# A change to a kernel

A Trainium2 kernel in raw Bass. Each change is traced through the code before it is run; then its result is given, and at the end why.

## The inputs

From the reference program:

~~~python
kernel_name = 'mk_macaron_d1_jaxref_r2_a7ff87'
~~~

The reference program's inputs, by name, type and shape:

~~~text
L0_attn_x: float32 [1, 4096, 1024]
L0_attn_W_in: float32 [2048, 1024]
L0_attn_conv_w: float32 [1024, 4]
L0_attn_conv_b: float32 [1024]
L0_attn_W_xproj: float32 [96, 1024]
L0_attn_W_dt: float32 [1024, 64]
L0_attn_b_dt: float32 [1024]
L0_attn_A_log: float32 [1024, 16]
L0_attn_Dskip: float32 [1024]
L0_attn_W_out: float32 [1024, 1024]
L0_ffn_weight: float32 [1024, 1024]
L0_ffn_bias: float32 [1024]
~~~

## The kernel

This version passes the check below. Parts that the changes do not touch are left out, as marked.

~~~python
from contextlib import ExitStack
import concourse.bass as bass
from concourse import mybir
ALU = mybir.AluOpType
ACT = mybir.ActivationFunctionType
AX_X = mybir.AxisListType.X
# ... lines 7 to 12 stand in the diff
L, D = 4096, 1024
NS = 16
R = 64
G = D // P
HALF = 512
T1 = 512
C1 = L // T1
TT1 = T1 // P
T2 = 256
C2 = L // T2
TT2 = T2 // P
# ... lines 24 to 31 left out
def wait(eng, sem, count):
    if isinstance(count, int) and count <= 0:
        return
    eng.wait_ge(sem, count)
# ... lines 36 to 39 left out
def row_stats(dve, nc, row, stats, mv, vn, idle, chain, ready, read, k):
    for h in range(2):
        ins = nc.vector.bn_stats(stats[:, 6 * h:6 * h + 6], row[:, h * HALF:(h + 1) * HALF])
    ins.then_inc(chain, 1)
# ... lines 44 to 47 left out
    wait(dve, read, k)
    nc.vector.tensor_scalar(vn[:, 0:1], mv[:, 1:2], EPS, 1.0 / (XS * XS), ALU.add, ALU.mult)
    nc.vector.tensor_scalar(vn[:, 1:2], mv[:, 0:1], -1.0, None, ALU.mult).then_inc(ready, 1)
def row_scale(pool, nc, vn, minus_half, sn, ready, chain, done, used, k):
    wait(pool, ready, k + 1)
    wait(pool, used, k)
    nc.gpsimd.tensor_tensor(sn[:, 0:1], vn[:, 0:1], minus_half, ALU.pow).then_inc(chain, 1)
    wait(pool, chain, k + 1)
    nc.gpsimd.tensor_tensor(sn[:, 1:2], vn[:, 1:2], sn[:, 0:1], ALU.mult).then_inc(done, 1)
def first_pass(nc, sem, ins, tern, wu_all, consts, neg_a, ident, split_dram, dram):
    with ExitStack() as ctx:
# ... lines 59 to 65 stand in the diff
        dt_b = sb("dt_b", [P, G])
        dskip = sb("dskip", [P, D])
        wu = [wu_all[:, 0], wu_all[:, 1]]
        xin = [sb(f"xin{i}", [P, D]) for i in range(2)]
        x1 = [sb(f"x1_{i}", [P, D]) for i in range(2)]
        xn = [sb(f"xn{i}", [P, D]) for i in range(2)]
        xt = sb("xt", [P, 2, G, P], F16)
        xz = [sb(f"xz{i}", [P, 2, 2, G, T2], F16) for i in range(2)]
        up = [sb(f"up{i}", [P, T1 + 3]) for i in range(2)]
        acc = [sb(f"acc{i}", [P, T1]) for i in range(2)]
        halo = sb("halo", [P, G, 3])
        u = [sb(f"u{i}", [P, G, T1]) for i in range(2)]
        late = sb("late", [P, 4 * 2 * T1])
        y0 = [late[:, i * 2 * T1:(i + 1) * 2 * T1].rearrange("p (t n) -> p t n", t=TT1) for i in range(2)]
        rel = [late[:, (4 + i) * T1:(5 + i) * T1] for i in range(2)]
        ex = [late[:, (6 + i) * T1:(7 + i) * T1] for i in range(2)]
        w_parts = [late[:, i * 4 * T1:(i + 1) * 4 * T1].bitcast(F16).rearrange("p (a k m) -> p a k m", a=2, k=2)
                   for i in range(2)]
        late2 = sb("late2", [P, 4 * T1])
# ... lines 85 to 90 stand in the diff
        res = sb("res", [P, T1])
        dt = [sb(f"dt{i}", [P, T1]) for i in range(2)]
        small = sb("small1", [P, 64])
        part = sb("part", [P, 4, 4])
        whole = sb("whole", [P, 4, 2])
        tmp = sb("tmp", [P, 4, 4])
        stats = [small[:, 0:12], small[:, 12:24]]
        mv = [small[:, 24:26], small[:, 26:28]]
        vn = [small[:, 28:30], small[:, 30:32]]
        sn = [small[:, 32:34], small[:, 34:36]]
        minus_half = consts["minus_half"]
# ... lines 102 to 107 left out
        const_loaded, const_done = sem("const_loaded1"), sem("const_done1")
# ... lines 109 to 125 left out
        ffn_full = sem("ffn_full")
        xz_stored = [sem(f"xz_stored{i}") for i in range(2)]
        u_full, up_done, conv_chain, conv_done = sem("u_full"), sem("up_done"), sem("conv_chain"), sem("conv_done")
        silu_done = sem("silu_done")
        s_full = [sem(f"s_full{i}") for i in range(2)]
        s_free = [sem(f"s_free{i}") for i in range(2)]
        y0_stored = [sem(f"y0_stored{i}") for i in range(2)]
        b_stored, ct_stored = sem("b_stored"), sem("ct_stored")
        hb_stored = sem("half_bias_stored")
        abs_done, exp_done, ln_done = sem("abs_done"), sem("exp_done"), sem("ln_done")
# ... lines 136 to 141 stand in the diff
        NU = len(units) // 2
        def last(k):
            return isinstance(k, int) and k + 1 >= L // P
# ... lines 145 to 154 stand in the diff
        def turned(k, f_on):
            if isinstance(k, int):
                return 0 < k <= L // P
            return f_on
        def had_u(i, j):
            before = i if j else i - 1
            return not isinstance(i, int) or 0 <= before < C1
        ITEMS, STAGES = 24, 3
        def w_items(i, j):
            if i > 0:
# ... lines 165 to 175 left out
        LAST, LPAR = C1 - 1, (C1 - 1) % 2
        last_rel = rel + [xin[0][:, 0:T1], xin[0][:, T1:2 * T1]]
        last_ex = ex + [xin[1][:, 0:T1], xin[1][:, T1:2 * T1]]
        last_lg = lg + [xn[0][:, 0:T1], xn[0][:, T1:2 * T1]]
        def beat_units(b, kinds):
            return [(v, *units[v]) for v in BEATS[b] if units[v][0] in kinds]
        def softplus_ring(d, g):
            if d == LAST:
# ... lines 184 to 186 left out
            if prologue:
                prologue()
            for j in range(TT1):
                step(-1, 1, j, True, False, False)
            for j in range(TT1):
                step(0, 0, j, True, True, False)
            for i in range(1, C1 - 1):
                for j in range(TT1):
                    step(i, i % 2, j, True, True, True)
            tail()
# ... lines 197 to 203 stand in the diff
                         (dt_b[:], ins["b_dt"].rearrange("(g p) -> p g", p=P)),
                         (dskip[:], ins["Dskip"].partition_broadcast(P)),
                         (neg_a[:], ins["A_log"].rearrange("(g p) n -> p g n", p=P))]
                def load_x(k, b, row):
                    wait_alone(sp, xn_done[0], k - 1)
                    wait_alone(sp, xb_done, k - 1)
                    sp.dma_start(xin[b][:], ins["x"][bass.ds(row, P), :]).then_inc(x_loaded[b], 16)
                sources = [ins["W_in"].rearrange("(k p) m -> p k m", p=P)[:, :, 0:D],
                           ins["W_in"].rearrange("(k p) m -> p k m", p=P)[:, :, D:2 * D],
                           ins["W_out"].rearrange("(k p) m -> p k m", p=P)]
# ... lines 214 to 226 left out
                        load_w(t + STAGES)
                load_x(0, 0, 0)
                for i in range(4):
                    sp.dma_start(ffn_stage[:, i * 2 * D:(i + 1) * 2 * D].rearrange("p (k m) -> p k m", k=2),
                                 ins["W_ffn"].rearrange("(k p) m -> p k m", p=P)[:, 2 * i:2 * i + 2, :]
                                 ).then_inc(ffn_loaded[i], 16)
                load_x(1, 1, P)
                with nc.allow_non_contiguous_dma(reason="small constants"):
                    for dst, src in loads:
                        sp.dma_start(dst, src).then_inc(const_loaded, 16)
                for t in range(STAGES):
                    load_w(t)
                def s_stores(d, j, phase):
                    for unit in s_units(j, phase, "xcy") + s_units_before(j, phase):
                        s_store(d, *unit)
                def s_store(d, v, kind, g):
                        if kind == "x":
                            wait_alone(sp, s_free[v % 2], d * NU + v // 2 + 1)
                            sp.dma_start(dram["b"][bass.ds(d * 2, 2)].rearrange("h n t -> n h t"),
                                         xdbl[R:R + NS, :].rearrange("n (h t) -> n h t", h=2)).then_inc(b_stored, 16)
                        if kind == "c":
                            wait_alone(sp, s_free[v % 2], d * NU + v // 2 + 1)
                            with nc.allow_non_contiguous_dma(reason="64 bytes a token"):
                                sp.dma_start(dram["ct"][bass.ds(d * T1, T1), :].rearrange("(t p) n -> p t n", p=P),
                                             ct[:]).then_inc(ct_stored, 16)
                        if kind == "y" and g % 2:
                            wait_alone(sp, s_free[v % 2], d * NU + v // 2 + 1)
                            sp.dma_start(dram["y0"][bass.ds(d * T1, T1), (g - 1) * P:(g + 1) * P].rearrange(
                                "(t p) n -> p t n", p=P), y0[g // 2 % 2]).then_inc(y0_stored[g // 2 % 2], 16)
                        if kind == "d":
                            wait_alone(sp, dt_done, d * G + g + 1)
# ... lines 258 to 268 left out
                def tail():
                    store_xz(LAST, LPAR)
                    for v, (kind, g) in enumerate(units):
                        s_store(LAST - 1, v, kind, g)
                    for v in (1, 2, 3, 7, 4, 6, 12, 8, 9, 11, 13, 17, 15, 16):
                        s_store(LAST, v, *units[v])
# ... lines 275 to 307 left out
            def _(pool):
# ... lines 309 to 320 left out
                def times_u(d, dpar, g):
                    q = d * G + g
                    wait(pool, dt_done, q + 1)
                    wait(pool, dt_stored[g % 2], (d * (G // 2) + g // 2) * 32)
                    nc.gpsimd.tensor_tensor(dtu[g % 2], dt[g % 2][:], u[dpar][:, g, :], ALU.mult).then_inc(dtu_done, 1)
                def s_work(d, dpar, j, phase):
                    for v, kind, g in s_units_before(j, phase):
                        times_u(d, dpar, g)
                def tail():
                    for d in (LAST - 1, LAST):
                        for g in range(G):
                            times_u(d, d % 2, g)
                def step(i, par, j, f_on, u_on, s_on):
# ... lines 334 to 350 left out
                    if s_on:
                        for phase in range(4):
                            s_work(i - 1, 1 - par, j, phase)
                drive(pool, step, prologue, tail)
            @block.scalar
            def _(act):
# ... lines 357 to 361 left out
                def high(n, k, dst, b):
                    wait(act, tr_full[n][b], k + 1)
                    nc.scalar.activation(dst, p_tr[b][:].rearrange("p (g t) -> p g t", g=4), ACT.Copy).then_inc(hi_done[n][b], 1)
                def u_work(i, g):
                    q = i * G + g
                    wait(act, u_full, q + 1)
                    wait(act, conv_done, q - 1)
                    nc.scalar.activation(up[g % 2][:, 3:3 + T1], p_u[g % 2][:], ACT.Copy,
                                         scale=consts["u_scale"]).then_inc(up_done, 1)
                def silu(i, par, g):
                    q = i * G + g
                    wait(act, conv_done, q + 1)
                    if g == 0:
# ... lines 375 to 380 stand in the diff
                        s_unit(d, *unit)
                def s_unit(d, v, kind, g):
                        if kind == "x":
                            wait(act, s_full[v % 2], d * NU + v // 2 + 1)
                            wait(act, b_stored, d * 16)
# ... lines 386 to 391 stand in the diff
                            softplus_ln(d, g)
                def relu_abs(d, v, g):
                    q = d * G + g
                    into, mag, _ = softplus_ring(d, g)
                    wait(act, s_full[v % 2], d * NU + v // 2 + 1)
                    wait(act, dt_done, q - 3 if d == LAST and g >= 4 else q - 1)
                    if d == 0:
                        act.wait_ge(w_item_done, ITEMS)
                        for b in range(2):
                            act.wait_ge(parts_stored[b], 16 * 4)
                    if d == LAST and g == 2:
# ... lines 403 to 406 left out
                    nc.scalar.activation(mag, p_s[v % 2][:], ACT.Abs, bias=dt_b[:, g:g + 1]).then_inc(s_free[v % 2], 1)
                def softplus_exp(d, v, g):
                    mag = softplus_ring(d, g)[1]
                    wait(act, s_free[v % 2], d * NU + v // 2 + 1)
# ... lines 411 to 415 left out
                def tail():
                    for b in range(2):
                        high(1, L // P - 1, xz[LPAR][:, 0, 1, 4 * b:4 * b + 4, P:2 * P], b)
                    u_work(LAST - 1, G - 1)
                    silu(LAST - 1, 1 - LPAR, G - 1)
                    for b in range(G):
                        u_work(LAST, b)
                        for unit in beat_units(b, "xd"):
                            s_unit(LAST - 1, *unit)
                        silu(LAST, LPAR, b)
                    s_unit(LAST, units.index(("x", 0)), "x", 0)
                    for g in range(0, G, 2):
                        pair = [(units.index(("d", g + k)), g + k) for k in range(2)]
                        for v, gg in pair:
                            relu_abs(LAST, v, gg)
                        for v, gg in pair:
                            softplus_exp(LAST, v, gg)
                        for v, gg in pair:
                            softplus_ln(LAST, gg)
                def prologue():
                    normalise(0, xin[0][:], 0)
                    for b in range(2):
                        high(0, 0, xt[:, 0, 4 * b:4 * b + 4, :], b)
                    for h in range(4):
                        act.wait_ge(tern_step, 1 + h)
# ... lines 441 to 447 stand in the diff
                        if split:
                            act.wait_ge(factor_done, m + 1)
                            act.wait_ge(w_loaded[t % 3], (t // 3 + 1) * 16)
                            if m:
                                wait(act, parts_stored[t % 2], 16 * (((m - 1) * 4 + q) // 2))
                            hi = w_parts[t % 2][:, 0] if m else wu[0][:, 2 * q:2 * q + 2, :]
                            nc.scalar.activation(hi, w_stage[t % 3].rearrange("p (k m) -> p k m", k=2), ACT.Copy,
                                                 scale=tmp[:, m, 2:3]).then_inc(w_hi_done, 1)
                def step(i, par, j, f_on, u_on, s_on):
                    k = (i + 1) * TT1 + j
# ... lines 458 to 477 left out
                        u_work(i, 2 * j)
                    if s_on:
                        s_work(i - 1, j, 1)
                    if f_on and not last(k):
                        wait(act, ffn_full, k * 2 + 2)
                        for b in range(2):
                            high(0, k + 1, xt[:, 0, 4 * b:4 * b + 4, :], b)
                    w_high(w_second(i, j))
                    if u_on:
                        silu(i, par, 2 * j)
# ... lines 488 to 493 stand in the diff
                        nc.scalar.mul(neg_a[:], neg_a[:], -1.0).then_inc(a_done, 1)
                        act.wait_ge(a_done, 2)
                drive(act, step, prologue, tail)
            @block.vector
            def _(dve):
                def low(n, k, src_hi, dst, b):
                    wait(dve, hi_done[n][b], k + 1)
                    nc.vector.tensor_tensor(dst, p_tr[b][:].rearrange("p (g t) -> p g t", g=4), src_hi,
                                            ALU.subtract).then_inc(tr_split[n][b], 1)
                def conv(i, g):
# ... lines 504 to 506 left out
                    wait(dve, conv_chain, q * 4 + 1)
                    wait(dve, up_done, q + 1)
                    wait(dve, silu_done, q - 1)
                    nc.vector.tensor_scalar(dst[:], src[:, 0:T1], conv_w[:, g, 0:1], conv_b[:, g:g + 1],
                                            ALU.mult, ALU.add).then_inc(conv_chain, 1)
                    for tap in (1, 2):
                        wait(dve, conv_chain, q * 4 + 1 + tap)
                        nc.vector.scalar_tensor_tensor(out=dst[:], in0=src[:, tap:tap + T1], scalar=conv_w[:, g, tap:tap + 1],
                                                       in1=dst[:], op0=ALU.mult, op1=ALU.add).then_inc(conv_chain, 1)
                    nc.vector.tensor_copy(halo[:, g, :], src[:, T1:T1 + 3])
                    wait(dve, conv_chain, q * 4 + 4)
# ... lines 518 to 524 stand in the diff
                    if kind == "c":
                        wait(dve, s_full[v % 2], d * NU + v // 2 + 1)
                        wait(dve, ct_stored, d * 16)
                        nc.vector.tensor_copy(ct[:], p_s[v % 2][:, 0:TT1 * P].rearrange(
                            "p (t n) -> p t n", t=TT1)[:, :, R + NS:R + 2 * NS]).then_inc(s_free[v % 2], 1)
                    if kind == "y":
                        wait(dve, s_full[v % 2], d * NU + v // 2 + 1)
                        wait(dve, y0_stored[g // 2 % 2], (d * 2 + g // 4) * 16)
                        if d == 0:
                            for b in range(2):
                                dve.wait_ge(parts_stored[b], 16 * 4)
                        nc.vector.tensor_tensor(y0[g // 2 % 2][:, :, (g % 2) * P:(g % 2 + 1) * P],
# ... lines 537 to 546 stand in the diff
                        wait(dve, ln_done, q + 1)
                        wait(dve, sp_chain, q * 3 + 2)
                        nc.vector.tensor_tensor(res[:], log, res[:], ALU.add).then_inc(sp_chain, 1)
                        wait(dve, sp_chain, q * 3 + 3)
                        wait(dve, dtu_done, q - 1)
                        wait(dve, dt_stored[g % 2], (d * (G // 2) + g // 2) * 32)
                        nc.vector.tensor_tensor(dt[g % 2][:], res[:], pos, ALU.add).then_inc(dt_done, 1)
                def tail():
                    for b in range(2):
                        hi, lo = (xz[LPAR][:, a, 1, 4 * b:4 * b + 4, P:2 * P] for a in range(2))
                        low(1, L // P - 1, hi, lo, b)
                    conv(LAST - 1, G - 1)
# ... lines 559 to 564 stand in the diff
                            for unit in beat_units(b, "cy"):
# ... lines 566 to 572 stand in the diff
                    steps[0] += 1
                    ins_.then_inc(w_small, 1)
                    dve.wait_ge(w_small, steps[0])
                def over_quarters(m, n, op):
                    link(nc.vector.tensor_reduce(whole[:, m, 0:1], part[:, m, 0:n], AX_X, op))
                    nc.vector.memset(small[:, 42:43], 0.0).then_inc(part_done, 1)
                def prologue():
                    nc.vector.memset(halo[:], 0.0)
                    dve.wait_ge(x_loaded[0], 16)
                    row_stats(dve, nc, xin[0], stats[0], mv[0], vn[0], small[:, 40:41], ln_chain[0], stats_ready[0], scale_ready[0], 0)
                    for h in range(4):
                        dve.wait_ge(ffn_loaded[h], 16)
                        ins_ = nc.vector.tensor_reduce(part[:, 3, h:h + 1], ffn_stage[:, h * 2 * D:(h + 1) * 2 * D], AX_X,
# ... lines 586 to 589 left out
                        low(0, 0, xt[:, 0, 4 * b:4 * b + 4, :], xt[:, 1, 4 * b:4 * b + 4, :], b)
                    dve.wait_ge(whole_done, 1)
                    link(nc.vector.tensor_scalar(tmp[:, 3, 0:1], whole[:, 3, 1:2], 1.0 / (D * D), None, ALU.mult))
                    link(nc.vector.tensor_scalar(tmp[:, 3, 1:2], tmp[:, 3, 0:1], EPS_FFN, None, ALU.add))
                    link(nc.vector.reciprocal(tmp[:, 3, 2:3], tmp[:, 3, 1:2]))
                    nc.vector.tensor_scalar(consts["ffn_scale"], tmp[:, 3, 0:1], 0.5 / XS, None, ALU.mult)
                    for h in range(5):
                        if h < 4:
                            w = ffn_stage[:, h * 2 * D:(h + 1) * 2 * D]
                            nc.vector.tensor_scalar(w, w, tmp[:, 3, 2:3], -1.0, ALU.mult, ALU.max).then_inc(tern_low, 1)
                        if h:
# ... lines 601 to 607 stand in the diff
                    link(nc.vector.tensor_scalar(tmp[:, m, 1:2].bitcast(I32), tmp[:, m, 0:1].bitcast(I32),
                                                 EXPONENT, None, ALU.bitwise_and))
                    link(nc.vector.reciprocal(tmp[:, m, 3:4], tmp[:, m, 1:2]))
                    if m == 0:
                        link(nc.vector.tensor_scalar(consts["u_scale"], tmp[:, 0, 1:2], 1.0 / (WS * XS), None, ALU.mult))
                    if m == 1:
                        link(nc.vector.tensor_scalar(consts["half_z"], tmp[:, 1, 1:2], 0.5 / (WS * XS), None, ALU.mult))
                    if m == 2:
                        link(nc.vector.tensor_scalar(consts["out_scale"], tmp[:, 2, 1:2], consts["half_z"], 1.0 / WS,
                                                     ALU.mult, ALU.mult))
                    nc.vector.tensor_scalar(tmp[:, m, 2:3], tmp[:, m, 3:4], WS, None, ALU.mult).then_inc(factor_done, 1)
                    dve.wait_ge(factor_done, m + 1)
                def w_work(items):
                    for t, m, q, split in items:
# ... lines 622 to 628 left out
                        else:
# ... lines 630 to 633 left out
                            nc.vector.scalar_tensor_tensor(out=lo, in0=w_stage[t % 3].rearrange("p (k m) -> p k m", k=2),
                                                           scalar=tmp[:, m, 2:3], in1=hi,
                                                           op0=ALU.mult, op1=ALU.subtract).then_inc(w_item_done, 1)
                def step(i, par, j, f_on, u_on, s_on):
# ... lines 638 to 662 left out
                    if s_on:
                        s_work(d, 1 - par, j, 0)
                    if u_on:
                        conv(i, 2 * j)
                    if s_on:
                        s_work(d, 1 - par, j, 1)
                    if f_on and not last(k):
                        for b in range(2):
                            low(0, k + 1, xt[:, 0, 4 * b:4 * b + 4, :], xt[:, 1, 4 * b:4 * b + 4, :], b)
                    w_work(w_second(i, j))
# ... lines 673 to 678 stand in the diff
                def turn(n, k):
                    wait(pe, xn_done[n], k + 1)
                    for b in range(2):
                        if n:
                            if not last(k):
                                wait(pe, tr_split[0][b], k + 2)
                        else:
                            wait(pe, tr_split[1][b], k - 1)
                        for q in range(4):
                            g = 4 * b + q
                            mm = nc.tensor.transpose(p_tr[b][:, q * P:(q + 1) * P], xn[n][:, g * P:(g + 1) * P], ident[:])
                        mm.then_inc(tr_full[n][b], 1)
                def ffn(k):
                    wait(pe, x1_done, k * 2)
                    for h in range(2):
                        for g in range(G):
# ... lines 695 to 698 left out
                            for a in range(2):
                                mm = nc.tensor.matmul(p_ffn[h][:], xt[:, a, g, :], tern[:, g, h * HALF:(h + 1) * HALF],
                                                      start=(g == 0 and a == 0), stop=(g == G - 1 and a == 1))
                        mm.then_inc(ffn_full, 1)
                def u_product(i, par, g):
                    wait(pe, up_done, i * G + g - 1)
                    n = 0
                    for kk in range(G):
                        for wa, xa in ((0, 0), (0, 1), (1, 0)):
                            mm = nc.tensor.matmul(p_u[g % 2][:].rearrange("p (h t) -> p h t", h=2),
                                                  wu[wa][:, kk, g * P:(g + 1) * P], xz[par][:, xa, :, kk, :],
                                                  start=(n == 0), stop=(n == 3 * G - 1))
                            n += 1
                    mm.then_inc(u_full, 1)
                def s_work(d, dpar, j, phase):
                    for unit in s_units(j, phase):
                        s_unit(d, dpar, *unit)
                def s_unit(d, dpar, v, kind, g):
                        wait(pe, s_free[v % 2], d * NU + v // 2)
# ... lines 718 to 724 stand in the diff
                                                      start=(q == 0), stop=(q == G - 1))
                        if kind == "y":
                            wait(pe, silu_done, d * G + g + 1)
                            for t in range(TT1):
                                mm = nc.tensor.transpose(ps[:, t * P:(t + 1) * P], u[dpar][:, g, t * P:(t + 1) * P], ident[:])
                        if kind == "c":
                            wait(pe, s_free[x_bank], d * NU + x_nth)
                            for t in range(TT1):
# ... lines 733 to 740 stand in the diff
                    pe.wait_ge(ident_step, 3)
                    turn(0, 0)
                def tail():
                    turn(1, L // P - 1)
                    s_unit(LAST - 1, 1 - LPAR, 0, "y", 0)
                    for b in range(2):
                        wait(pe, tr_split[1][b], L // P)
                    for b in range(G):
                        u_product(LAST, LPAR, b)
                        for unit in beat_units(b, "xycd")[0 if b else 1:]:
                            s_unit(LAST - 1, 1 - LPAR, *unit)
                    for v, (kind, g) in enumerate(units):
                        s_unit(LAST, LPAR, v, kind, g)
# ... lines 754 to 778 left out
def second_pass(nc, sem, ins, tern, consts, neg_a, ident, split_dram, dram, out):
    with ExitStack() as ctx:
        def sb(name, shape, dt=F32):
            return ctx.enter_context(nc.sbuf_tensor(name, shape, dt))
        wz = sb("wz", [P, 2, G, D], F16)
        wo = sb("wo", [P, 2, G, D], F16)
# ... lines 785 to 796 left out
        y = [[sb(f"y{i}{t}", [P, D]) for t in range(TT2)] for i in range(2)]
        xz = sb("xz_2", [P, 2, G, T2], F16)
        x1 = [sb(f"x1_2{t}", [P, D]) for t in range(TT2)]
# ... lines 800 to 802 left out
        xn = sb("xn_2", [P, D])
        y2 = sb("y2", [P, D])
        part = [sb(f"y_part{i}", [P, D]) for i in range(3)]
# ... lines 806 to 811 left out
        p_ht = banks("p_ht", TT2, (P, D))
# ... lines 813 to 853 left out
        def summed(c, n):
            if n in Y_SUM:
                return y_summed[c % 2], (c // 2 * len(Y_SUM) + Y_SUM.index(n) + 1) * 16
            return y2_summed, (c * len(Y2_SUM) + Y2_SUM.index(n) + 1) * 16
        def part_of(c, n):
            return c * len(SUMMED) + SUMMED.index(n)
# ... lines 860 to 863 left out
        def sequence(i):
            return [(n, *unit) for n in range(NS) for on, table in zip(flags(i), (FFN, OUT, ZED)) if on
                    for unit in table.get(n, [])]
# ... lines 867 to 872 left out
        def place(i, kind, t, x):
            j = i + 1 if (kind, t) == ("n", 1) else i
            at = [u[1:] for u in sequence(j)].index((kind, t, x))
# ... lines 876 to 884 left out
        with nc.Block() as block:
# ... lines 886 to 990 left out
            def _(pool):
# ... lines 992 to 1019 left out
                def add_part(c, cpar, n):
                    into, sums, done = (y[cpar][1], Y_SUM, y_summed[cpar]) if n in Y_SUM else (y2, Y2_SUM, y2_summed)
                    wait(pool, y_added[1], c * NS + n + 1)
                    if sums.index(n):
                        wait(pool, *summed(c, sums[sums.index(n) - 1]))
                    pool.dma_start(into[:], part[part_of(c, n) % 3][:], accum_op=ALU.add).then_inc(done, 16)
                def merge(c, cpar):
                    wait(pool, *summed(c, Y2_SUM[-1]))
                    wait(pool, *summed(c, Y_SUM[Y_SUM.index(MERGE) - 1]))
# ... lines 1029 to 1072 left out
            def _(act):
# ... lines 1074 to 1089 left out
                def keep_last(c, n):
# ... lines 1091 to 1093 left out
                    nc.scalar.activation(last_h[:, n, :], h[n % 2][:, :, T2 - 1], ACT.Copy).then_inc(last_kept, 1)
                def part_state(i, par, n):
# ... lines 1096 to 1107 left out
                    nc.scalar.activation(into[:], p_ht[1][:], ACT.Copy, scale=ct[par][:, 1, n:n + 1]
# ... lines 1109 to 1114 left out
                def high(i, kind, t):
                    for x in range(2):
                        b, m = place(i, kind, t, x)
                        wait(act, g_full[b], m + 1)
                        nc.scalar.activation(tokt[:, 0, 4 * x:4 * x + 4, :], p_g[b][:].rearrange("p (g t) -> p g t", g=4),
                                             ACT.Copy).then_inc(hi_done, 1)
                def low(i, kind, t):
                    for x in range(2):
                        b, m = place(i, kind, t, x)
                        wait(act, hi_taken, (i - 1) * 8 + HALVES[kind, t] + x + 1)
                        nc.scalar.activation(tokt[:, 1, 4 * x:4 * x + 4, :], p_g[b][:].rearrange("p (g t) -> p g t", g=4),
                                             ACT.Copy).then_inc(g_free[b], 1)
                def mean_abs(i, c, cpar, t):
# ... lines 1128 to 1133 left out
                    nc.scalar.activation(xn[:], y[cpar][t][:], ACT.Abs, scale=1.0 / D,
                                         accum_out=gs[t][:, 0:1]).then_inc(abs_summed, 1)
                def scale_y(c, cpar, t):
                    wait(act, tok_scale, c * TT2 + t + 1)
                    nc.scalar.activation(y[cpar][t][:], y[cpar][t][:], ACT.Copy, scale=gs[t][:, 3:4]).then_inc(y_scaled, 1)
# ... lines 1139 to 1145 left out
                def body(i, par):
                    e_on, c_on, z_on = flags(i)
                    c = i - 1
                    for n in range(NS):
# ... lines 1150 to 1155 left out
                        for unit in halves_before(i, n):
                            low(*unit)
# ... lines 1158 to 1287 left out
            def _(pe):
                def turn_state(c, n):
                    wait(pe, scan_done, c * (NS * 4) + n * 4 + 4)
                    for t in range(TT2):
                        wait(pe, y_added[t], c * NS + n)
                        for g in range(G):
                            mm = nc.tensor.transpose(p_ht[t][:, g * P:(g + 1) * P], h[n % 2][:, g, t * P:(t + 1) * P], ident[:])
                        mm.then_inc(ht_full[t], 1)
                def unit(i, par, kind, t, x):
# ... lines 1297 to 1300 left out
                    if kind in "tn":
# ... lines 1302 to 1307 left out
                        for k in range(4):
                            g = 4 * x + k
                            mm = nc.tensor.matmul(p_g[b][:, k * P:(k + 1) * P], src[:, g * P:(g + 1) * P], ident[:],
                                                  start=(k == 0), stop=(k == 3), is_transpose=True)
                    if kind == "f":
                        for a in range(2):
                            wait_evac(i - t, "n", t, a)
                        for g in range(G):
                            for a in range(2):
                                mm = nc.tensor.matmul(p_g[b][:], tokt[:, a, g, :], tern[:, g, cols],
                                                      start=(n == 0), stop=(n == 2 * G - 1))
                                n += 1
                    if kind == "o":
# ... lines 1321 to 1324 left out
                        for g in range(G):
                            for ta, wa in ((0, 0), (0, 1), (1, 0)):
                                mm = nc.tensor.matmul(p_g[b][:], tokt[:, ta, g, :], wo[:, wa, g, cols],
                                                      start=(n == 0), stop=(n == 3 * G - 1))
                                n += 1
                    if kind == "z":
# ... lines 1331 to 1333 left out
                        for g in range(G):
                            for xa, wa in ((0, 0), (0, 1), (1, 0)):
                                mm = nc.tensor.matmul(p_g[b][:], xz[:, xa, g, t * P:(t + 1) * P], wz[:, wa, g, cols],
                                                      start=(n == 0), stop=(n == 3 * G - 1))
                                n += 1
                    mm.then_inc(g_full[b], 1)
# ... lines 1340 to 1350 left out
                def body(i, par):
                    e_on, c_on, z_on = flags(i)
                    seq = sequence(i)
                    for n in range(NS):
# ... lines 1355 to 1360 left out
                        for slot, kind, t, x in seq:
                            if slot == n:
                                unit(i, par, kind, t, x)
                drive(pe, body, lambda: None)
def macaron_block(nc, ins, out):
    dram = {
        "x1": nc.dram_tensor("x1_scratch", [L, D], F32, kind="Internal").ap(),
        "xz": nc.dram_tensor("xz_scratch", [C2, 2, P, G * T2], F16, kind="Internal").ap(),
        "y0": nc.dram_tensor("y0_scratch", [L, D], F32, kind="Internal").ap(),
        "dt": nc.dram_tensor("dt_scratch", [C2, P, G, T2], F32, kind="Internal").ap(),
        "dtu": nc.dram_tensor("dtu_scratch", [C2, P, G, T2], F32, kind="Internal").ap(),
        "b": nc.dram_tensor("b_scratch", [C2, NS, T2], F32, kind="Internal").ap(),
        "hb": nc.dram_tensor("half_bias_scratch", [P, D], F32, kind="Internal").ap(),
        "ct": nc.dram_tensor("ct_scratch", [L, NS], F32, kind="Internal").ap(),
    }
    split = [nc.dram_tensor(f"{n}_split", [P, 2 * G * D], F16, kind="Internal").ap() for n in ("wz", "wo")]
    with ExitStack() as ctx:
        def sem(name):
            return ctx.enter_context(nc.semaphore(name))
        tern = ctx.enter_context(nc.sbuf_tensor("tern", [P, G, D], F16))
        ident = ctx.enter_context(nc.sbuf_tensor("ident", [P, P], F32))
# ... lines 1382 to 1384 left out
        with nc.sbuf_tensor("wu", [P, 2, G, D], F16) as wu_t:
            first_pass(nc, sem, ins, tern, wu_t[:], consts, neg_a, ident, split, dram)
        second_pass(nc, sem, ins, tern, consts, neg_a, ident, split, dram, out)
def kernel(L0_attn_x, L0_attn_W_in, L0_attn_conv_w, L0_attn_conv_b, L0_attn_W_xproj, L0_attn_W_dt, L0_attn_b_dt,
# ... lines 1389 to 1392 left out
    arrays = {"x": L0_attn_x.reshape(L, D), "W_ffn": L0_ffn_weight.T, "bias": L0_ffn_bias, "W_in": L0_attn_W_in.T,
              "W_out": L0_attn_W_out.T, "W_xproj": L0_attn_W_xproj.T, "W_dt": L0_attn_W_dt.T,
# ... lines 1395 to 1398 left out
    ins = {n: nc.dram_tensor("in_" + n, list(a.shape), mybir.dt.from_np(a.dtype), kind="ExternalInput").ap()
           for n, a in arrays.items()}
    out = nc.dram_tensor("out", [L, D], F32, kind="ExternalOutput").ap()
    macaron_block(nc, ins, out)
    r = run_bass_kernel_spmd(nc, [{"in_" + n: a for n, a in arrays.items()}], core_ids=[0])
    return r.results[0]["out"].reshape(1, L, D)
~~~

## The check

Each version is built for the chip and then run in the instruction-level simulator with its race detector on. The run must end, and the outputs must be finite and agree with the reference within bounds. A version can fail by a data race, a semaphore race, a deadlock, NaN or inf, wrong values, a read of memory that it has not written, or a refusal by the build. The simulator fills memory that was never written with NaN and refuses most reads of bytes that still belong to an earlier tile. The race detector takes semaphore waits and drains, with what follows from them, as order. Queue order serves between TensorE's matmuls and transposes, except in the row-tile case below; on another engine it does not order a compute instruction's write after an earlier compute instruction's read, whatever the distance. It also counts as data races, when nothing orders them, two engines on one PSUM bank and 32-partition quadrant, reads included; two matmuls from different row tiles of one tiling mode into one bank and quadrant; and two Pool instructions in which different Q7 cores both read or both write the same 16 partitions, the cores being counted from each operand's start partition. A wait on an engine's compute instruction covers its earlier compute instructions. Most reads of SBUF or PSUM bytes last written under another tensor's name are refused, padding included.

## Change 1, to the kernel above

~~~diff
--- before.py
+++ after.py
@@ -7,6 +7,7 @@
 F32 = mybir.dt.float32
 F16 = mybir.dt.float16
 I32 = mybir.dt.int32
+BF16 = mybir.dt.bfloat16
 RADD = bass.bass_isa.ReduceOp.add
 RABSMAX = bass.bass_isa.ReduceOp.absmax
 P = 128
@@ -59,7 +60,9 @@
         def sb(name, shape, dt=F32):
             return ctx.enter_context(nc.sbuf_tensor(name, shape, dt))
         wx = sb("wx", [P, G, R + 2 * NS])
-        wdt = sb("wdt", [R, D])
+        wdt = [sb(f"wdt{i}", [P, D], BF16) for i in range(3)]
+        xd = [sb(f"xd{i}", [P, T1], BF16) for i in range(2)]
+        xd_mid = sb("xd_mid", [R, T1], BF16)
         half_bias = sb("half_bias", [P, D])
         conv_w = sb("conv_w", [P, G, 4])
         conv_b = sb("conv_b", [P, G])
@@ -85,6 +88,7 @@
         lg = [late2[:, i * T1:(i + 1) * T1] for i in range(2)]
         dtu = [late2[:, (2 + i) * T1:(3 + i) * T1] for i in range(2)]
         w_stage = [u[1][:, 0:4, :].rearrange("p g t -> p (g t)"), u[1][:, 4:8, :].rearrange("p g t -> p (g t)"), late2[:]]
+        wdt_stage = u[0][:, 6:8, :].rearrange("p g t -> p (g t)")
         ffn_stage = wu_all.rearrange("p a k m -> p (a k m)").bitcast(F32)
         xdbl = sb("xdbl", [R + 2 * NS, T1])
         ct = sb("ct", [P, TT1, NS])
@@ -136,6 +140,8 @@
         sp_chain, dt_done, dtu_done = sem("softplus_chain"), sem("dt_done"), sem("dtu_done")
         dt_stored = [sem(f"dt_stored{i}") for i in range(2)]
         a_done = sem("a_done")
+        wdt_hi, wdt_rest = sem("wdt_hi"), sem("wdt_rest")
+        xd_hi, xd_chain = sem("xd_hi"), sem("xd_chain")
         units = [("y", 0), ("x", 0), ("y", 1), ("c", 0), ("d", 0), ("y", 2), ("d", 1), ("y", 3), ("d", 2), ("d", 3),
                  ("y", 4), ("d", 4), ("y", 5), ("d", 5), ("y", 6), ("d", 6), ("d", 7), ("y", 7)]
         per_phase = [(1, 1, 1, 1), (1, 1, 1, 2), (1, 1, 1, 1), (1, 2, 1, 1)]
@@ -145,10 +151,10 @@
         def s_units(j, phase, kinds="xycd"):
             before = sum(per_phase[j][:phase]) + sum(sum(n) for n in per_phase[:j])
             return [(v, *units[v]) for v in range(before, before + per_phase[j][phase]) if units[v][0] in kinds]
-        def s_units_before(j, phase):
+        def s_units_before(j, phase, kinds="d"):
             if phase:
-                return s_units(j, phase - 1, "d")
-            return s_units(j - 1, 3, "d") if j else []
+                return s_units(j, phase - 1, kinds)
+            return s_units(j - 1, 3, kinds) if j else []
         def unit_at(d, kind, g):
             v = units.index((kind, g))
             return v % 2, d * NU + v // 2 + 1
@@ -197,7 +203,8 @@
         with nc.Block() as block:
             @block.sync
             def _(sp):
-                loads = [(wx[:], ins["W_xproj"].rearrange("(g p) m -> p g m", p=P)), (wdt[:], ins["W_dt"]),
+                loads = [(wx[:], ins["W_xproj"].rearrange("(g p) m -> p g m", p=P)), (wdt_stage[0:R], ins["W_dt"]),
+                         (wdt_stage[R:2 * R], ins["W_dt"]),
                          (half_bias[:], ins["bias"].partition_broadcast(P)),
                          (conv_w[:], ins["conv_w"].rearrange("(g p) k -> p g k", p=P)),
                          (conv_b[:], ins["conv_b"].rearrange("(g p) -> p g", p=P)),
@@ -375,6 +382,8 @@
                         wait(act, dtu_done, (i - 1) * G)
                         b, m = unit_at(i - 2, "y", G - 1)
                         wait(act, s_full[b], m)
+                    if i == 0 and g == 6:
+                        act.wait_ge(wdt_rest, 2)
                     nc.scalar.activation(u[par][:, g, :], acc[g % 2][:], ACT.Silu).then_inc(silu_done, 1)
                 def s_work(d, j, phase):
                     for unit in s_units(j, phase, "xd"):
@@ -386,6 +395,9 @@
                             b, m = unit_at(d - 1, "d", G - 1)
                             wait(act, s_full[b], m)
                             nc.scalar.activation(xdbl[:], p_s[v % 2][0:R + 2 * NS, :], ACT.Copy).then_inc(s_free[v % 2], 1)
+                            wait(act, s_free[v % 2], d * NU + v // 2 + 1)
+                            nc.scalar.activation(xd[0][0:R, :], xdbl[0:R, :], ACT.Copy).then_inc(xd_hi, 1)
+                            nc.scalar.activation(xd[1][R:2 * R, :], xdbl[0:R, :], ACT.Copy).then_inc(xd_hi, 1)
                         if kind == "d":
                             relu_abs(d, v, g)
                             softplus_exp(d, v, g)
@@ -441,7 +453,7 @@
                         nc.scalar.activation(tern[:, 2 * h:2 * h + 2, :].rearrange("p k m -> p (k m)"),
                                              ffn_stage[:, h * 2 * D:(h + 1) * 2 * D], ACT.Copy, bias=-ROUND
                                              ).then_inc(tern_done, 1)
-                    act.wait_ge(const_loaded, 16 * 8)
+                    act.wait_ge(const_loaded, 16 * 9)
                     nc.scalar.mul(half_bias[:], half_bias[:], 0.5).then_inc(const_done, 1)
                 def w_high(items):
                     for t, m, q, split in items:
@@ -488,6 +500,13 @@
                     if s_on:
                         s_work(i - 1, j, 2)
                         s_work(i - 1, j, 3)
+                    if i == 0 and j == 0:
+                        nc.scalar.activation(wdt[0][:], wdt_stage, ACT.Copy).then_inc(wdt_hi, 1)
+                        act.wait_ge(wdt_hi, 1)
+                        nc.scalar.activation(wdt[2][0:R, :], wdt[0][0:R, :], ACT.Copy).then_inc(wdt_hi, 1)
+                    if i == 0 and j == 1:
+                        act.wait_ge(wdt_rest, 1)
+                        nc.scalar.activation(wdt[1][:], wdt_stage, ACT.Copy).then_inc(wdt_hi, 1)
                     if i == 0 and j == TT1 - 1:
                         nc.scalar.activation(neg_a[:], neg_a[:], ACT.Exp).then_inc(a_done, 1)
                         act.wait_ge(a_done, 1)
@@ -518,7 +537,7 @@
                     nc.vector.scalar_tensor_tensor(out=dst[:], in0=src[:, 3:3 + T1], scalar=conv_w[:, g, 3:4],
                                                    in1=dst[:], op0=ALU.mult, op1=ALU.add).then_inc(conv_done, 1)
                 def s_work(d, dpar, j, phase):
-                    for unit in s_units(j, phase, "cy") + s_units_before(j, phase):
+                    for unit in s_units(j, phase, "cy") + s_units_before(j, phase, "xd"):
                         s_unit(d, *unit)
                 def s_unit(d, v, kind, g):
                     q = d * G + g
@@ -537,10 +556,21 @@
                                                 p_s[v % 2][:].rearrange("p (t n) -> p t n", t=TT1),
                                                 dskip[:, g * P:(g + 1) * P].unsqueeze(1).to_broadcast([P, TT1, P]),
                                                 ALU.mult).then_inc(s_free[v % 2], 1)
+                    if kind == "x":
+                        wait(dve, xd_hi, d * 2 + 1)
+                        nc.vector.tensor_tensor(xd[0][R:2 * R, :], xdbl[0:R, :], xd[0][0:R, :], ALU.subtract).then_inc(xd_chain, 1)
+                        wait(dve, dt_done, d * G)
+                        nc.vector.tensor_tensor(res[0:R, :], xdbl[0:R, :], xd[0][0:R, :], ALU.subtract).then_inc(xd_chain, 1)
+                        wait(dve, xd_chain, d * 4 + 2)
+                        nc.vector.tensor_copy(xd_mid[:], res[0:R, :]).then_inc(xd_chain, 1)
+                        wait(dve, xd_chain, d * 4 + 3)
+                        nc.vector.tensor_tensor(xd[1][0:R, :], res[0:R, :], xd_mid[:], ALU.subtract).then_inc(xd_chain, 1)
                     if kind == "d":
                         pos, mag, log = softplus_ring(d, g)
                         wait(dve, dt_done, q)
                         wait(dve, exp_done, q + 1)
+                        if g == 0:
+                            wait(dve, xd_chain, d * 4 + 4)
                         nc.vector.tensor_scalar(res[:], mag, 1.0, -1.0, ALU.add, ALU.add).then_inc(sp_chain, 1)
                         wait(dve, sp_chain, q * 3 + 1)
                         nc.vector.tensor_tensor(res[:], mag, res[:], ALU.subtract).then_inc(sp_chain, 1)
@@ -559,6 +589,8 @@
                     s_unit(LAST - 1, 0, "y", 0)
                     for b in range(G):
                         conv(LAST, b)
+                        if b == 0:
+                            s_unit(LAST - 1, units.index(("x", 0)), "x", 0)
                         if b:
                             for unit in beat_units(b - 1, "d"):
                                 s_unit(LAST - 1, *unit)
@@ -566,7 +598,7 @@
                                 s_unit(LAST - 1, *unit)
                     for unit in beat_units(G - 1, "d"):
                         s_unit(LAST - 1, *unit)
-                    for v in (0, 2, 3, 5, 7, 4, 6, 10, 12, 8, 9, 14, 11, 13, 17, 15, 16):
+                    for v in (0, 1, 2, 3, 5, 7, 4, 6, 10, 12, 8, 9, 14, 11, 13, 17, 15, 16):
                         s_unit(LAST, v, *units[v])
                 steps = [0]
                 def link(ins_):
@@ -601,7 +633,7 @@
                             w = ffn_stage[:, (h - 1) * 2 * D:h * 2 * D]
                             dve.wait_ge(tern_low, h)
                             nc.vector.tensor_scalar(w, w, 1.0, ROUND, ALU.min, ALU.add).then_inc(tern_step, 1)
-                    dve.wait_ge(const_loaded, 16 * 8)
+                    dve.wait_ge(const_loaded, 16 * 9)
                 def factor(m):
                     dve.wait_ge(whole_done, m + 2)
                     link(nc.vector.tensor_scalar(tmp[:, m, 0:1], whole[:, m, 1:2], TINY, None, ALU.max))
@@ -673,6 +705,13 @@
                     if s_on:
                         s_work(d, 1 - par, j, 2)
                         s_work(d, 1 - par, j, 3)
+                    if i == 0 and j == 1:
+                        dve.wait_ge(wdt_hi, 1)
+                        nc.vector.tensor_tensor(wdt_stage, wdt_stage, wdt[0][:], ALU.subtract).then_inc(wdt_rest, 1)
+                    if i == 0 and j == 2:
+                        dve.wait_ge(wdt_hi, 3)
+                        nc.vector.tensor_tensor(wdt[2][R:2 * R, :], wdt_stage[R:2 * R], wdt[1][R:2 * R, :],
+                                                ALU.subtract).then_inc(wdt_rest, 1)
                 drive(dve, step, prologue, tail)
             @block.tensor
             def _(pe):
@@ -718,7 +757,7 @@
                         ps = p_s[v % 2]
                         if kind == "x":
                             if isinstance(d, int) and d == 0:
-                                pe.wait_ge(const_loaded, 16 * 8)
+                                pe.wait_ge(const_loaded, 16 * 9)
                             for q in range(G):
                                 wait(pe, silu_done, d * G + q + 1)
                                 mm = nc.tensor.matmul(ps[0:R + 2 * NS, :], wx[:, q, :], u[dpar][:, q, :],
@@ -733,8 +772,14 @@
                                 mm = nc.tensor.transpose(ps[:, t * P:t * P + R + 2 * NS], xdbl[:, t * P:(t + 1) * P],
                                                          ident[0:R + 2 * NS, 0:R + 2 * NS])
                         if kind == "d":
-                            wait(pe, s_free[x_bank], d * NU + x_nth)
-                            mm = nc.tensor.matmul(ps[:], wdt[:, g * P:(g + 1) * P], xdbl[0:R, :], start=True, stop=True)
+                            if d == 0:
+                                pe.wait_ge(wdt_rest, 2)
+                            wait(pe, xd_chain, d * 4 + 1)
+                            mm = nc.tensor.matmul(ps[:], wdt[0][:, g * P:(g + 1) * P], xd[0][:], start=True, stop=False)
+                            mm = nc.tensor.matmul(ps[:], wdt[1][:, g * P:(g + 1) * P], xd[0][:], start=False, stop=False)
+                            wait(pe, xd_hi, d * 2 + 2)
+                            wait(pe, xd_chain, d * 4 + 4)
+                            mm = nc.tensor.matmul(ps[:], wdt[2][:, g * P:(g + 1) * P], xd[1][:], start=False, stop=True)
                         mm.then_inc(s_full[v % 2], 1)
                 x_bank, x_nth = unit_at(0, "x", 0)
                 def prologue():
~~~

### Trace

1. The diff in order.
 - Adds `BF16`.
 - `wdt` becomes three [128, 1024] bf16 tiles; adds `xd[0..1]` [128, 512] bf16 and `xd_mid` [64, 512] bf16.
 - `wdt_stage` is a view of `u[0][:, 6:8, :]`.
 - Four semaphores: `wdt_hi`, `wdt_rest`, `xd_hi`, `xd_chain`.
 - `s_units_before` takes `kinds`, default "d".
 - Sync loads W_dt twice; `const_loaded` waits go from 16 * 8 to 16 * 9 in three places.
 - Scalar: silu guard at i = 0, g = 6; two `xd` copies in unit x; weight pieces at the ends of steps (0,0) and (0,1).
 - Vector: unit x added, a `xd_chain` wait at g = 0, tail entries for x, weight subtractions at the ends of steps (0,1) and (0,2).
 - Tensor: unit d becomes three bf16 matmuls, K = 128.

2. Space. Old `wdt` took 4096 bytes a partition; new tiles take 3*2048 + 2*1024 + 1024 = 9216, so +5120. The first-pass tiles printed: wx 3072, half_bias 4096, conv_w/conv_b/dt_b 192, dskip 4096, xin/x1/xn 24576, xt 4096, xz 32768, up 4120, acc 4096, halo 96, u 32768, late 16384, late2 8192, xdbl 2048, ct 256, res 2048, dt 4096, small/part/whole/tmp 416. These make 147416. With the new tiles 156632. Outside: tern 16384, ident 512, wu 32768, neg_a 512 = 50176. Total 206808. The Trainium skill's SBUF page gives about 208 KiB usable, 212992. About 6184 bytes remain for padding and the small constants, whose allocation lines are left out. It fits.

3. Load count. The old list is wx, wdt, half_bias, conv_w, conv_b, dt_b, dskip, neg_a: 8. Two W_dt loads make 9, and 16 * 9 is awaited by Scalar, Vector and Tensor. `wdt_stage` is 2*512 = 1024 columns; partitions 0:64 and 64:128 are both filled under the name of `u0`, so reading all 128 touches no unwritten byte. `w_stage` uses `u[1]` and `late2`, not `u[0]`.

4. Weight pieces. Scalar (0,0): `wdt[0]` from the stage, `wdt_hi` 1; waits 1; `wdt[2][0:R]` from it, `wdt_hi` 2. Vector (0,1): waits `wdt_hi` 1, subtracts in place, `wdt_rest` 1. Scalar (0,1): waits `wdt_rest` 1, writes `wdt[1]`, `wdt_hi` 3. Vector (0,2): waits 3, writes `wdt[2][R:2 * R]`, `wdt_rest` 2. Its read of its own earlier subtraction is ordered through `wdt_rest` 1 and `wdt_hi` 3. Both inputs start at partition 64, so no split-quadrant pair arises.

5. Does silu overwrite the stage early? Slices g = 0..5 lie outside 6:8. Before g = 6, `act.wait_ge(wdt_rest, 2)` covers Vector's two uses and, through `wdt_hi` 3, Scalar's own reads. Slice 7 comes later on the same queue behind that wait. Could it lock? `silu(i, par, 2 * j)` puts g = 6 in step (0,3); Vector posts 2 at the end of (0,2), behind its wait for `wdt_hi` 3, which Scalar posts at the end of (0,1). Scalar's wait at the end of (0,1) comes after its printed u_work, high, w_high and silu of that step, which feed Vector. No cycle.

6. Unit x, first trip d = 0. Scalar writes `xdbl`, waits `s_free[1]` >= 1, copies to `xd[0][0:R]` (`xd_hi` 1) and `xd[1][R:2 * R]` (`xd_hi` 2). The next increment of `s_free[1]` belongs to v = 3, which Tensor fills only after this one. Vector waits `xd_hi` 1; chain 1 is the mid part at partitions 64:128, chain 2 is `res[0:R]`; it waits 2, rounds into `xd_mid`, chain 3; waits 3, writes `xd[1][0:R]`, chain 4. Input pairs all start at partition 0. Tensor waits chain 1 before `xd[0]`, then `xd_hi` 2 and chain 4 before `xd[1]`. All 128 rows of both are written.

7. Middle trip d = 3: can the new writes hit trip 2's readers? Scalar, before writing `xdbl`, waits `s_full` for d = 2, unit ("d", 7). Tensor had waited `xd_hi` 6 and `xd_chain` 12 for that unit, so Scalar's copies and all four Vector operations of d = 2 are complete. The Trainium skill's tensor engine page states that matmuls complete in program order, so Tensor's earlier reads are covered too. Vector's wait on `xd_hi` 7 inherits this for `xd[0][R:2 * R]`, `xd_mid` and `xd[1][0:R]`; the write-after-read on Vector's own `xd_mid` is therefore ordered.

8. `res` is shared with softplus. Before `res[0:R]` is written, `wait(dve, dt_done, d * G)` covers the last read of the previous trip (24 at d = 3). At g = 0 the `xd_chain` wait for d * 4 + 4 covers both x-phase reads before `res` is rewritten. Closed in both directions.

9. Order in a step. Phase counts put x (v = 1) in j = 0 phase 1; Vector takes it in phase 2 after y1. Tensor meets d0 (v = 4) at j = 1, phase 0. d7 (v = 16) is in j = 3 phase 2 and Vector takes it in phase 3, so trip d's `dt_done` count is complete before trip d + 1's x. Pool and Sync keep the "d" default.

10. Tail. For d = 6 Vector does x after `conv(LAST, 0)`. `BEATS` is left out, but whether Scalar meets x in beat 0 or 1, its predecessors need only convolution 0 or older, and Tensor's x needs silu of d = 6, finished before the loop. For d = 7 Vector's order is 0, 1, 2; x waits `dt_done` 56, complete after `beat_units(G - 1, "d")`. `xd_chain` gets four per trip: chunks 0 to 5 in the main loop, 6 and 7 here. No count is missed or doubled.

11. Values. First matmul: W0*(hi + mid); second: W1*(hi + mid); third: W0*lo + W2*hi. The row halves pair correctly. Omitted terms are W1*lo, W2*mid and smaller, about 2^-24 relative. start/stop are True/False, False/False, False/True on one bank, with no other Tensor group between them. The operands are bf16 on both sides with fp32 output in PSUM, and partition offsets are 0 and 64.

12. Weighing. No fault followed. The riskiest access is Scalar rewriting `xdbl` and `xd` over the previous chunk's Vector reads; `wait(act, s_full[b], m)` closes it through Tensor's `wait(pe, xd_chain, d * 4 + 4)`. The remaining doubt is the unseen small allocations and any unseen `const_loaded` wait. The version is expected to pass.

Verdict before the run: it passes the check (chance of passing: 88 in 100).

### Result

The version passed the check. It also gave the right result on a Trainium2 chip.

## Why change 1 passed

A near version deadlocked:

~~~text
DeadlockException: Deadlock detected!
simulate(): machine quiescent with 6 timeline(s) still parked — deadlock:
  Core 0: PL waits for DVE, DVE waits for PL.
  Core 0: PL is stuck at I-824 (TensorTensor, kernel.py:332): dt_done (Sem170) is 0 and must be >= 1. DVE I-3448 (TensorTensor, kernel.py:583) would add 1, but comes 24 instructions after I-3409, where DVE is stuck; 63 more instructions would add to it.
  Core 0: DVE is stuck at I-3409 (EventSemaphore, just before kernel.py:688): xb_done (Sem123) is 9 and must be >= 10. PL I-828 (TensorTensor, kernel.py:348) would add 1, but comes 2 instructions after I-824, where PL is stuck; 22 more instructions would add to it.
[cut]
~~~

From that version to this one:

~~~diff
--- before.py
+++ after.py
@@ -152,8 +152,8 @@
             before = sum(per_phase[j][:phase]) + sum(sum(n) for n in per_phase[:j])
             return [(v, *units[v]) for v in range(before, before + per_phase[j][phase]) if units[v][0] in kinds]
-        def s_units_before(j, phase):
+        def s_units_before(j, phase, kinds="d"):
             if phase:
-                return s_units(j, phase - 1, "xd")
-            return s_units(j - 1, 3, "xd") if j else []
+                return s_units(j, phase - 1, kinds)
+            return s_units(j - 1, 3, kinds) if j else []
         def unit_at(d, kind, g):
             v = units.index((kind, g))
@@ -245,5 +245,5 @@
                     load_w(t)
                 def s_stores(d, j, phase):
-                    for unit in s_units(j, phase, "xcy") + [n for n in s_units_before(j, phase) if n[1] == "d"]:
+                    for unit in s_units(j, phase, "xcy") + s_units_before(j, phase):
                         s_store(d, *unit)
                 def s_store(d, v, kind, g):
@@ -538,5 +538,5 @@
                                                    in1=dst[:], op0=ALU.mult, op1=ALU.add).then_inc(conv_done, 1)
                 def s_work(d, dpar, j, phase):
-                    for unit in s_units(j, phase, "cy") + s_units_before(j, phase):
+                    for unit in s_units(j, phase, "cy") + s_units_before(j, phase, "xd"):
                         s_unit(d, *unit)
                 def s_unit(d, v, kind, g):
~~~

The easiest break was sharing one helper among queues. Vector must now meet unit x, while Pool must not: Pool's `s_work` ignores `kind` and calls `times_u(d, dpar, g)` for every unit returned. `def s_units_before(j, phase, kinds="d")` keeps x from Pool, and only Vector asks for it, with `s_units_before(j, phase, "xd")`.

In the near version the helper always used "xd". At d = 0, j = 0, phase 2, Pool received ("x", 0) and issued `times_u` with q = 0. That call waits for `dt_done` 1, which Vector posts only for d0: unit v = 4, met by Tensor at j = 1 phase 0 and by Vector one phase later. The message shows this cycle. Pool is stuck at `dt_done` >= 1 with its `xb_done` increment two instructions behind. Vector is stuck at `xb_done` >= 10, 24 instructions before the `dt_done` increment. In the near version Sync filtered out x with `if n[1] == "d"`; Pool had no filter.

The deciding rule comes from the code and the message: an in-order queue that waits for a count cannot reach its own later increment on which the producer depends.

The x arithmetic is ordered by `xd_hi`, `xd_chain` and the wait on `dt_done` at `d * G`.

The trace in hindsight. The forecast was right. Step 9 decided it: "Pool and Sync keep the "d" default" is the fact that separates this version from the deadlocked one, though the step did not follow what an x unit would make `times_u` wait for. Steps 6 to 8 closed the `xdbl`, `xd` and `res` hazards with correct counts: 6 and 12 for d = 2, 7 and 24 for d = 3. Space recounts to 206808 bytes.



Step 2 rested on unseen small allocations, step 5 on partly unseen step bodies, step 10 on the left-out `BEATS`, and step 12 on possible unseen `const_loaded` waits. The passing check settles these for the simulator, and the correct chip result is reported separately.

To carry over. When a helper that lists work units gains a new kind, expand it for every queue that calls it. Check that each consumer tests the kind or that the helper keeps it from that consumer, and that any new wait is posted without needing that queue's later instructions.
